# Rescheduling the hand-over from the last attention pair to the feed-forward phase, and the order of the final down-projection matmuls

A Trainium2 kernel in raw Bass, reviewed for correctness before it was run.

## The reference

~~~python
import numpy as np
import jax
import jax.numpy as jnp
def _softmax(x, axis=-1):
    return jax.nn.softmax(x, axis=axis)
def _gelu(x):
    return jax.nn.gelu(x, approximate=True)
def _silu(x):
    return jax.nn.silu(x)
def _sigmoid(x):
    return jax.nn.sigmoid(x)
def _layernorm(x, axis=-1, eps=1e-05):
    m = jnp.mean(x, axis=axis, keepdims=True)
    v = jnp.var(x, axis=axis, keepdims=True)
    return (x - m) / jnp.sqrt(v + eps)
def _scatter_add(tgt, idx, src, axis=0):
    return tgt.at[idx].add(src)
def _segment_sum(src, seg, n):
    return jax.ops.segment_sum(src, seg, n)
kernel_name = 'mk_seq_preln_d1_jaxref_r2_746ca2'
def setup_inputs(seed: int=0):
    np.random.seed(seed)
    _w = jnp.asarray
    def _L0_attn_setup():
        import jax, jax.numpy as jnp
        import numpy as np
        B, S, E, H = (2, 1024, 512, 16)
        HD = E // H
        LAMBDA_INIT = 0.8
        EPS = 1e-06
        key = jax.random.key(seed)
        ks = jax.random.split(key, 8)
        return {'x': jax.random.normal(ks[0], (B, S, E), dtype=jnp.float32), 'w_qkv': jax.random.normal(ks[1], (E, 3 * E), dtype=jnp.float32) * E ** (-0.5), 'wo': jax.random.normal(ks[2], (E, E), dtype=jnp.float32) * E ** (-0.5), 'lambda_q1': jax.random.normal(ks[3], (HD,), dtype=jnp.float32) * 0.1, 'lambda_q2': jax.random.normal(ks[4], (HD,), dtype=jnp.float32) * 0.1, 'lambda_k1': jax.random.normal(ks[5], (HD,), dtype=jnp.float32) * 0.1, 'lambda_k2': jax.random.normal(ks[6], (HD,), dtype=jnp.float32) * 0.1, 'norm_w': jnp.ones((H, HD), dtype=jnp.float32)}
    _L0_attn_in = _L0_attn_setup()
    def _L0_ffn_setup():
        import jax, jax.numpy as jnp
        import numpy as np
        def _bitlinear(x, w_latent):
            scale = jax.lax.stop_gradient(jnp.clip(jnp.mean(jnp.abs(w_latent), axis=1, keepdims=True), 1e-05, None))
            tern = jnp.clip(jnp.round(w_latent / scale), -1.0, 1.0)
            w = w_latent + jax.lax.stop_gradient(tern - w_latent)
            return x @ (w * scale).T
        key = jax.random.key(seed)
        ks = jax.random.split(key, 6)
        dim, hidden, rank = (512, 2048, 16)
        B, S = (4, 2048)
        x = jax.random.normal(ks[0], (B, S, dim), dtype=jnp.float32)
        w_fc = 0.02 * jax.random.normal(ks[1], (hidden, dim), dtype=jnp.float32)
        w_proj = 0.02 * jax.random.normal(ks[2], (dim, hidden), dtype=jnp.float32)
        u = 0.02 * jax.random.normal(ks[3], (hidden, rank), dtype=jnp.float32)
        v = 0.02 * jax.random.normal(ks[4], (rank, dim), dtype=jnp.float32)
        fast_b = jax.random.normal(ks[5], (rank, rank), dtype=jnp.float32)
        gate = jnp.float32(0.05)
        return {'x': x, 'fast_b': fast_b, 'w_fc': w_fc, 'w_proj': w_proj, 'u': u, 'v': v, 'gate': gate}
    _L0_ffn_in = _L0_ffn_setup()
    _d = {'L0_attn_x': _L0_attn_in['x'], 'L0_attn_w_qkv': _L0_attn_in['w_qkv'], 'L0_attn_wo': _L0_attn_in['wo'], 'L0_attn_lambda_q1': _L0_attn_in['lambda_q1'], 'L0_attn_lambda_q2': _L0_attn_in['lambda_q2'], 'L0_attn_lambda_k1': _L0_attn_in['lambda_k1'], 'L0_attn_lambda_k2': _L0_attn_in['lambda_k2'], 'L0_attn_norm_w': _L0_attn_in['norm_w'], 'L0_ffn_fast_b': _L0_ffn_in['fast_b'], 'L0_ffn_w_fc': _L0_ffn_in['w_fc'], 'L0_ffn_w_proj': _L0_ffn_in['w_proj'], 'L0_ffn_u': _L0_ffn_in['u'], 'L0_ffn_v': _L0_ffn_in['v'], 'L0_ffn_gate': _L0_ffn_in['gate']}
    _x0 = _d['L0_attn_x']
    _d['L0_attn_x'] = jax.random.normal(jax.random.fold_in(jax.random.key(seed), 1), (8, 1024, 512), dtype=_x0.dtype)
    del _x0
    return _d
def reference(L0_attn_x, L0_attn_w_qkv, L0_attn_wo, L0_attn_lambda_q1, L0_attn_lambda_q2, L0_attn_lambda_k1, L0_attn_lambda_k2, L0_attn_norm_w, L0_ffn_fast_b, L0_ffn_w_fc, L0_ffn_w_proj, L0_ffn_u, L0_ffn_v, L0_ffn_gate):
    def _L0_attn_ref(x, w_qkv, wo, lambda_q1, lambda_q2, lambda_k1, lambda_k2, norm_w):
        import jax, jax.numpy as jnp
        import numpy as np
        B, S, E, H = (2, 1024, 512, 16)
        HD = E // H
        LAMBDA_INIT = 0.8
        EPS = 1e-06
        b, s, e = x.shape
        qkv = x @ w_qkv
        q, k, v = jnp.split(qkv, 3, axis=-1)
        def to_heads(t):
            return t.reshape(b, s, H, HD).transpose(0, 2, 1, 3)
        q, k, v = (to_heads(q), to_heads(k), to_heads(v))
        q1, q2 = jnp.split(q, 2, axis=-1)
        k1, k2 = jnp.split(k, 2, axis=-1)
        scale = 1.0 / jnp.sqrt(jnp.asarray(HD, dtype=x.dtype))
        a1 = jax.nn.softmax(jnp.einsum('bhsd,bhtd->bhst', q1, k1) * scale, axis=-1)
        a2 = jax.nn.softmax(jnp.einsum('bhsd,bhtd->bhst', q2, k2) * scale, axis=-1)
        lam = jnp.exp(jnp.dot(lambda_q1, lambda_k1)) - jnp.exp(jnp.dot(lambda_q2, lambda_k2)) + LAMBDA_INIT
        a = a1 - lam * a2
        out = jnp.einsum('bhst,bhtd->bhsd', a, v)
        rms = jnp.sqrt(jnp.mean(out * out, axis=-1, keepdims=True) + EPS)
        out_n = out / rms * norm_w[None, :, None, :] * (1.0 - LAMBDA_INIT)
        out_cat = out_n.reshape(b, H * s, HD)
        out_final = out_cat.transpose(0, 2, 1).reshape(b, s, e)
        return out_final @ wo
    def _L0_ffn_ref(x, fast_b, w_fc, w_proj, u, v, gate):
        import jax, jax.numpy as jnp
        import numpy as np
        def _bitlinear(x, w_latent):
            scale = jax.lax.stop_gradient(jnp.clip(jnp.mean(jnp.abs(w_latent), axis=1, keepdims=True), 1e-05, None))
            tern = jnp.clip(jnp.round(w_latent / scale), -1.0, 1.0)
            w = w_latent + jax.lax.stop_gradient(tern - w_latent)
            return x @ (w * scale).T
        h = _bitlinear(x, w_fc) + gate * (x @ v.T @ fast_b.T @ u.T)
        r = jnp.maximum(h, 0.0)
        return _bitlinear(r * r, w_proj)
    x = L0_attn_x
    x = x + _L0_attn_ref(_layernorm(x, axis=-1), L0_attn_w_qkv, L0_attn_wo, L0_attn_lambda_q1, L0_attn_lambda_q2, L0_attn_lambda_k1, L0_attn_lambda_k2, L0_attn_norm_w)
    x = x + _L0_ffn_ref(_layernorm(x, axis=-1), L0_ffn_fast_b, L0_ffn_w_fc, L0_ffn_w_proj, L0_ffn_u, L0_ffn_v, L0_ffn_gate)
    return x
_drawn_inputs = setup_inputs
def setup_inputs(seed=0):
    import zlib
    import numpy as np
    out = dict(_drawn_inputs(seed))
    spreads = {'L0_attn_norm_w': (1.0, 0.2)}
    factors = {'L0_attn_lambda_q1': 2.892,
     'L0_attn_lambda_k1': 5.667,
     'L0_attn_lambda_k2': 3.179,
     'L0_ffn_fast_b': 8.0,
     'L0_ffn_u': 8.0,
     'L0_ffn_v': 8.0}
    for name, (base, spread) in spreads.items():
        noise = np.random.default_rng([zlib.crc32(name.encode()), seed]).standard_normal(out[name].shape)
        drawn = base * np.exp(spread * noise) if base else spread * noise
        out[name] = jnp.asarray(drawn.astype(out[name].dtype))
    for name, factor in factors.items():
        out[name] = (out[name] * factor).astype(out[name].dtype)
    return out
~~~

## The kernel before

This version passed the check below.

Parts that the change does not touch are left out, as marked.

~~~python
import numpy as np
import concourse.bass as bass
from concourse import mybir
from contextlib import ExitStack
F32 = mybir.dt.float32
FR = mybir.dt.float32r
BF16 = mybir.dt.bfloat16
I32 = mybir.dt.int32
ALU = mybir.AluOpType
ACT = mybir.ActivationFunctionType
AX = mybir.AxisListType
B, S, E, H, HD = 8, 1024, 512, 16, 32
HID, RANK = 2048, 16
NP = H // 2
G = 16 * NP
SCALE = float(1.0 / np.sqrt(np.float32(HD)))
LAMBDA_INIT = 0.8
SAFE, TINY = 41.0, 2.0 ** -10
RING, NPB = 2, 4
NPAIR = B * NP
NSLOT = 16 * NPAIR
NC = 2 * B
NB2 = B * S // 512
TILES = (0, 4, 1, 5, 2, 6, 3, 7)
PIECES = {0: (0, 0, 6), 1: (0, 6, 12), 2: (1, 0, 8), 3: (1, 8, 12), 4: (2, 0, 6), 5: (2, 6, 12)}
UP_PIECES = {0: ((0, 0, 6),), 1: ((0, 6, 9), (1, 0, 3)), 2: ((1, 3, 9),), 3: ((2, 0, 6),), 4: ((2, 6, 9), (3, 0, 3)),
             5: ((3, 3, 9),)}
TILE_BANK = (6, 7, 6)
ORDER = ((0, 1, 8, 2, 3, 9, 4, 5, 10, 6, 7, 11), (0, 1, 8, 2, 3, 4, 5, 6, 7, 9, 10, 11))
STG = 8
FIRST_TURN = (6, 5)
ROWS = 50
LOWP = NPAIR - NP
UPP = LOWP + 1
NUP = 4 * (NPAIR - UPP)
MAGIC = 12582912.0
UNIT_AT = (7, 9, 11, 12)
TURN_P, SUM_P, PROJ_P = 1, 17, 33
def n_half(gg, c):
    return 2 * gg + c + 1
def n_add(P, j, t):
    return (2 * P + j) * 7 + max(t, 1)
def rows_bank(n, k):
    return 6 + k % 2
def sum_bank(P, j):
    return 6 if j == 0 and P >= UPP else 7
def tile_of(m):
    return 2 * m if m < 4 else 2 * (m - 4) + 1
def kind_of(T):
    C, i = divmod(T, 12)
    return C, ORDER[C % 2][i]
def shift_bank(P):
    return 0 if P else 4
def turned(P):
    return min(12 + P, 4 * NC + 8)
def part_of(P):
    return (P // 4 + 3, P % 4) if P // 4 + 3 < NC + 2 else None
def build(nc, x, wqkv, wo, lq1, lq2, lk1, lk2, norm_w, fast_b, w_fc, w_proj, u, v, gate, out):
    x2d = nc.dram_tensor("x2_scratch", [B * S, E], F32, kind="Internal").ap()
    qsc = nc.dram_tensor("q_scratch", [2, 4, 8, 2, 16, S], F32, kind="Internal").ap()
    ksc = nc.dram_tensor("k_scratch", [2, 4, 8, 2, 16, S], F32, kind="Internal").ap()
    vsc = nc.dram_tensor("v_scratch", [2, NP, 128, 8, 64], F32, kind="Internal").ap()
    rsc = nc.dram_tensor("r_scratch", [NUP, 128, 512], F32, kind="Internal").ap()
    tna = nc.dram_tensor("t_scratch", [4, 128, HID], BF16, kind="Internal").ap()
    ttd = nc.dram_tensor("tt_scratch", [4, 128, 16, 128], BF16, kind="Internal").ap()
    tpd = nc.dram_tensor("tp_scratch", [128, 16, E], BF16, kind="Internal").ap()
    out_rows = out.rearrange("b s e -> (b s) e")
    with ExitStack() as top:
        ps = top.enter_context(nc.psum_tensor("ps", [128, 8, 512], F32))
        def sem(name):
            return top.enter_context(nc.semaphore(name))
        def sbuf(ctx, name, shape, dt=F32):
            return ctx.enter_context(nc.sbuf_tensor(name, shape, dt))
# ... lines 74 to 113 left out
        with ExitStack() as al:
            tP = sbuf(al, "tP", [128, 16, E], FR)
        xt0 = sbuf(g1, "xt0", [128, 2, 4, 512], FR)
        xin = sbuf(g1, "xin", [128, 4, E])
# ... lines 118 to 142 left out
        with ExitStack() as al:
            hh_ = sbuf(al, "hh_", [128, 3, 512], FR)
            sb2a = sbuf(al, "sb2a", [128, 512])
            with ExitStack() as al2:
# ... lines 147 to 149 left out
        with ExitStack() as al:
            hl_ = sbuf(al, "hl_", [128, 3, 512], FR)
            sb2b = sbuf(al, "sb2b", [128, 512])
            with ExitStack() as al2:
# ... lines 154 to 226 left out
        s_sc, s_exp, s_add, s_pv, s_gpe, s_gdve = (
            sem(n) for n in ("s_sc", "s_exp", "s_add", "s_pv", "s_gpe", "s_gdve"))
        s_sum, s_rln, s_rex, s_pt, s_ot, s_tr, s_raw, s_osq, s_ssq, s_rmln, s_rmex, s_on, s_oth, s_otl, s_owo, s_x2v = (
            sem(n) for n in ("s_sum", "s_rln", "s_rex", "s_pt", "s_ot", "s_tr", "s_raw", "s_osq", "s_ssq", "s_rmln",
                             "s_rmex", "s_on", "s_oth", "s_otl", "s_owo", "s_x2v"))
        s_scl, s_lru, s_fbm, s_dg, s_us, s_mag = (
# ... lines 233 to 236 left out
        s_vp, s_prp, s_rep = (sem(n) for n in ("s_vp", "s_prp", "s_rep"))
        s_yt, s_yh, s_yl, s_zp, s_za, s_zv, s_up, s_rb, s_sb, s_hh, s_hl, s_dn, s_dfin, s_fo, s_res = (
            sem(n) for n in ("s_yt", "s_yh", "s_yl", "s_zp", "s_za", "s_zv", "s_up", "s_rb", "s_sb", "s_hh", "s_hl",
                             "s_dn", "s_dfin", "s_fo", "s_res"))
        def stage(Q):
            return stp[:, (Q + 6) % STG] if Q < 16 else stg[:, Q % 2]
        def stage_v(V):
            return stg[:, 1, 0, :].bitcast(F32) if V == 7 else vsg[:, V % 2, :]
        def stored(e, Q):
            if Q < 16:
# ... lines 247 to 253 left out
        def x_chunk(C):
            if C >= NC:
                return x2d[(C - NC) * 512:(C - NC + 1) * 512, :].rearrange("(t p) e -> p t e", p=128)
            return x[C // 2, (C % 2) * 512:(C % 2) * 512 + 512, :].rearrange("(t p) e -> p t e", p=128)
        def xhi(C):
            return xt1[:, 0] if C % 2 else xt0[:, 0]
        def xlo(C):
            return xt1[:, 1] if C % 2 else xt0[:, 1]
        def y_parts(n):
            return (xhi(n), xlo(n)) if n < 2 else (yh[:, n % 2], yl[:, n % 2])
        def gpsimd_program(e):
            e.memset(ident[:], 0.0).then_inc(s_pool, 1)
# ... lines 266 to 309 left out
            pool_load_projection(e, 3)
            for P in range(UPP, LOWP + 4):
                pool_part_apply(e, P)
            e.wait_ge(s_xt, 4 * NC + 8)
# ... lines 314 to 320 left out
            for r in range(2):
                e.wait_ge(s_rbs[r], 16 * (NUP // 2))
            e.wait_ge(s_scl, 8 + 6)
            for n in range(4):
                e.tensor_scalar(dg[:, n, :], ident[:], scp[:, 0, n:n + 1], None, ALU.mult).then_inc(s_dg, 1)
            for uu in range(7, NUP):
                pool_load_up(e, uu)
            for rt in range(2):
                add_residual(e, NB2 - 1, rt)
        def n_magnitudes(v):
            return 23 * (v // 8) + 3 * (v % 8) + 2
        def pool_magnitudes(e, v):
            i, a = divmod(v, 8)
# ... lines 334 to 363 left out
        def pool_load_projection(e, g):
            e.dma_start(tP[:, 4 * g:4 * g + 4, :].rearrange("p k n -> p (k n)"),
                        tpd[:, 4 * g:4 * g + 4, :].rearrange("p k n -> p (k n)")).then_inc(s_tPl, 16)
        def pool_part_apply(e, P):
# ... lines 368 to 383 left out
        def sync_store_qk(e, b, c, i):
# ... lines 385 to 388 left out
            if c == 0 and b >= 2:
                last = (b - 2) * NP + 2 * (m % 4)
                e.wait_ge(s_ring[last % 2], 128 * (last // 2 + 1))
                e.wait_ge(s_ring[(last + 1) % 2], 128 * ((last + 1) // 2 + 1))
            for part in range(2):
                e.dma_start(sc[:, part, :, c * 512:(c + 1) * 512], stage(Q)[:, part, :].bitcast(F32)) \
                    .then_inc(s_stp[Q % STG] if Q < 16 else s_stg[Q % 2], 16)
# ... lines 396 to 431 left out
        def sync_load_v(e, P, half):
            b, q = divmod(P, NP)
            r, t0 = P % RING, 4 * half
            V = (2 * b + half) * 4 + 3
# ... lines 436 to 498 left out
        def sync_store_up(e, uu):
            e.wait_ge(s_rb, uu + 1)
            e.dma_start(rsc[uu], rbs[:, uu % 2, :]).then_inc(s_rbs[uu % 2], 16)
        def sync_post(e, X, d):
            if not 0 <= X < NPAIR:
                return
            b, p = divmod(X, NP)
            if d == 13:
# ... lines 507 to 516 left out
        def sync_rows(e, n):
            e.wait_ge(s_x2, 16 * NP * (n // 2 + 1))
            if n >= 3:
                e.wait_ge(s_res, 4 * (n - 2))
            elif n == 1:
                e.wait_ge(s_owo, NPAIR)
            else:
# ... lines 524 to 526 left out
        def sync_out(e, n, rt):
            if n < NB2 - 1:
                e.wait_ge(s_res, 4 * n + rt + 1)
            elif rt < 2:
                e.wait_ge(s_rep, rt + 1)
            else:
# ... lines 533 to 535 left out
        def sync_program(e):
# ... lines 537 to 539 left out
            e.dma_start(gatec, gate.partition_broadcast(128)).then_inc(s_small, 16)
            for i, l in enumerate((lq1, lk1, lq2, lk2)):
                e.dma_start(lam[:, i, :], l.partition_broadcast(128)).then_inc(s_small, 16)
            for i in range(4):
# ... lines 544 to 563 left out
            for P in range(NPAIR):
                w, more = P // 4, 3 * P + 24 < 24 * B
                for d in range(8):
# ... lines 567 to 592 left out
                    if d == 1 and P == LOWP:
                        sync_low_rank_v(e)
                    if P >= UPP and d in (2, 3, 5, 6):
                        sync_store_up(e, 4 * (P - UPP) + (2, 3, 5, 6).index(d))
                    sync_posts(e, P, d)
            sync_rows(e, 2)
# ... lines 599 to 605 left out
            for rt in range(4):
                sync_out(e, 0, rt)
            for n in range(NB2):
                if n >= 2:
                    for rt in range(4):
                        sync_out(e, n - 1, rt)
                    if n + 1 < NB2:
                        sync_rows(e, n + 1)
            for rt in range(4):
                sync_out(e, NB2 - 1, rt)
            for rt in range(4):
                e.wait_ge(s_out[rt], 16 * NB2)
        def pe_turn(e, C, k, bk):
            e.wait_ge(s_lnv, 16 * (C + 1))
# ... lines 620 to 635 left out
        def pe_tile(e, T, bk, n0, n1):
# ... lines 637 to 639 left out
            for n in range(n0, n1):
                k, part = divmod(n, 3)
                if T == 0 and part == 0:
                    e.wait_ge(s_wl, k + 1)
                if i == 0 and part == 0 and C < 3:
                    e.wait_ge(s_xtl, 4 * C + k + 1)
                elif i == 0 and n == 0:
                    e.wait_ge(s_xtl, 4 * C + 4)
                w = (wqh, wql, wqh)[part]
                xx = (xhi(C), xhi(C), xlo(C))[part]
                if i < 8:
                    m0 = TILES[i] * 128
# ... lines 652 to 670 left out
        def load_flag(e, b):
            e.wait_ge(s_flv, 6 * b + 5)
            return e.value_load(fl[0:1, 0:1], min_val=0, max_val=8)
        def pe_shift(e, flag, P):
            r, base_pe, base_dve, b0 = P % RING, 33 * P, 34 * P, shift_bank(P)
# ... lines 676 to 696 left out
        def pe_score(e, P, k, c):
# ... lines 698 to 701 left out
            if gg:
                e.wait_ge(s_exp, n_half(gg - 1, c))
            elif c == 0:
                e.wait_ge(s_ql, 16)
                e.wait_ge(s_v, 8)
# ... lines 707 to 711 left out
        def pe_pv(e, gg):
# ... lines 713 to 719 left out
            if t == 0:
# ... lines 721 to 724 left out
                if j == 0:
                    e.wait_ge(s_xtl, turned(P))
                elif P:
                    e.wait_ge(s_osq, P)
            for hh in range(2):
# ... lines 730 to 732 left out
                                   pr[:, sl, c, hh, :], start=(t == 0), stop=(t == 7), skip_group_check=True)
            ins.then_inc(s_pv, 1)
        def pe_sum(e, X, j):
            e.wait_ge(s_add, n_add(X, j, 7))
            if j == 0:
                e.wait_ge(s_rln, 2 * X)
                if 3 * X + 24 < 24 * B:
                    tile_read(e, 3 * X + 25)
                elif X >= UPP:
                    e.wait_ge(s_rb, 4 * (X - UPP) + 3)
            else:
                e.wait_ge(s_rln, 2 * X + 1)
                if X >= 2:
                    e.wait_ge(s_x2v, X - 1)
            for hh in range(2):
                for c in range(2):
                    c4 = 2 * hh + c
                    t = e.matmul(ps[32 * c4:32 * c4 + 32, sum_bank(X, j), :], ones[:],
                                 acc[:, j, (2 * c + hh) * 512:(2 * c + hh + 1) * 512], start=True, stop=True,
                                 skip_group_check=True)
            t.then_inc(s_sum, 1)
        def pe_post(e, X, d):
            if not 0 <= X < NPAIR:
                return
            if d == 3:
                e.wait_ge(s_ot, X + 1)
                for kk in range(4):
                    t = e.transpose(ps[:, 5, kk * 128:(kk + 1) * 128], ot[:, kk * 128:(kk + 1) * 128], ident[:])
                t.then_inc(s_tr, 1)
            if d in (14, 15):
                if d == 14:
                    e.wait_ge(s_otl, X + 1)
                    if X >= NPAIR - 2:
                        e.wait_ge(s_rln, 2 * NPAIR)
                    elif X + 2 >= UPP:
                        e.wait_ge(s_rb, 4 * (X + 2 - UPP) + 4)
                    else:
                        e.wait_ge(s_rln, 2 * X + 5)
                    e.wait_ge(s_wol, 1)
                    if X:
                        e.wait_ge(s_x2v, X)
                for kk in range(2 * d - 28, 2 * d - 26):
                    for i, (o_, w_) in enumerate(((oth, woh), (oth, wol), (otl, woh))):
                        t = e.matmul(ps[:, 7, :], o_[:, kk, :], w_[:, kk, :], start=(kk == 0 and i == 0),
                                     stop=(kk == 3 and i == 2))
                if d == 15:
# ... lines 779 to 794 left out
        def pe_early_up(e, P, a, n0, n1):
            uu = 4 * (P - UPP) + a
            n, i = divmod(uu, 16)
            if n0 == 0:
                if a == 0 and P == UPP:
                    e.wait_ge(s_za, 2)
                    e.wait_ge(s_zv, 2)
                    e.wait_ge(s_w2v, 4)
                elif a == 0:
                    e.wait_ge(s_rln, 2 * P - 1)
                    if P == UPP + 4:
                        e.wait_ge(s_za, 4)
                        e.wait_ge(s_zv, 4)
                elif a == 1:
                    e.wait_ge(s_rln, 2 * P)
                else:
                    e.wait_ge(s_rb, uu - 1)
                if i % 4 == 0 and n == 0:
                    e.wait_ge(s_tTl[i // 4], 16)
                if i == 0:
                    e.wait_ge(s_xtl, 4 * NC + 4 * (n + 1))
            pe_up(e, n, i, 6 + a % 2, n0, n1)
        def pe_late_up(e, n, i):
            uu = n * 16 + i
            if uu >= NUP + 2:
                e.wait_ge(s_rb, uu - 1)
            elif uu == NUP:
                e.wait_ge(s_pt, 2 * NPAIR - 1)
            else:
                e.wait_ge(s_osq, NPAIR)
            if i == 0:
                e.wait_ge(s_yl, 4 * (n - 1))
            pe_up(e, n, i, 4 + uu % 2, 0, 9)
        def pe_down(e, n, i):
            uu = n * 16 + i
            e.wait_ge(s_hl, uu + 1)
            if uu == 0:
                e.wait_ge(s_exp, 2 * NSLOT)
                e.wait_ge(s_tPl, 16 * 4)
            for rt in range(4):
                if i == 0 and n:
                    e.wait_ge(s_fo, 4 * (n - 1) + rt + 1)
                for part, h_ in enumerate((hh_, hl_)):
                    t = e.matmul(ps[:, rt, :], h_[:, uu % 3, rt * 128:(rt + 1) * 128], tP[:, i, :],
                                 start=(i == 0 and part == 0), stop=(i == 15 and part == 1))
                if i == 15:
                    t.then_inc(s_dfin, 1)
            if i < 15:
                t.then_inc(s_dn, 1)
        def pe_turn_rows(e, n, k):
            q = n - 2
            e.wait_ge(s_lnv, 16 * (3 + q + 1))
            if k >= 2:
                e.wait_ge(s_yl, 4 * q + k - 1)
            elif q:
                e.wait_ge(s_zv, 2 * n)
                e.wait_ge(s_za, 2 * n)
                e.wait_ge(s_yl, 4 * q)
            elif k:
                e.wait_ge(s_x2v, NPAIR)
            else:
# ... lines 856 to 859 left out
        def pe_low_rank(e, n):
# ... lines 861 to 864 left out
            if n == 0:
                e.wait_ge(s_vtv, 1)
            elif n == 1:
                e.wait_ge(s_rln, 2 * (LOWP + 4) + 1)
            i = 0
            for k in range(4):
# ... lines 871 to 888 left out
            if n == 0:
                e.wait_ge(s_utv, 1)
                e.wait_ge(s_fbm, 8)
            else:
                e.wait_ge(s_w2v, n)
            for t4 in range(4):
                i = 4 * n + t4
                t = e.matmul(ps[:, 6, t4 * 128:(t4 + 1) * 128], fbm[:, i % 8, :], ut[:, i // 8, :], start=True, stop=True)
            t.then_inc(s_w2p, 1)
        def pe_row_scales(e):
            e.wait_ge(s_pool, 12)
            e.wait_ge(s_dg, 4)
            e.wait_ge(s_rln, 2 * NPAIR - 1)
            e.matmul(ps[:, 6, :], on1[:], dg[:].rearrange("p a n -> p (a n)"), start=True, stop=True).then_inc(s_prp, 1)
        def tensor_program(e):
            e.wait_ge(s_pool, 7)
            for k in range(4):
                pe_turn(e, 0, k, k)
            for T in range(24):
                C, i = divmod(T, 12)
                if T >= 4:
                    tile_read(e, T - 4)
                else:
                    e.wait_ge(s_xtl, T + 1)
                if T == 21:
# ... lines 914 to 927 left out
            for P in range(NPAIR):
                q = P % NP
                for d in range(8):
# ... lines 931 to 944 left out
                    if d in PIECES and 3 * P + 24 < 24 * B:
                        a, n0, n1 = PIECES[d]
                        T = 24 + 3 * P + a
                        if n0 == 0:
                            if a == 1:
                                e.wait_ge(s_rln, 2 * P)
                                e.wait_ge(s_flv, 5)
                                e.wait_ge(s_xtl, 12)
                            elif a == 2:
                                tile_read(e, T - 2)
                                if q == NP - 1:
                                    e.wait_ge(s_flv, 6 * (P // NP + 1) + 5)
                            elif P:
                                tile_read(e, T - 1)
                            else:
                                e.wait_ge(s_xtl, 12)
                        pe_tile(e, T, TILE_BANK[a], n0, n1)
                    if P >= UPP and d in UP_PIECES:
                        for a, n0, n1 in UP_PIECES[d]:
                            pe_early_up(e, P, a, n0, n1)
# ... lines 965 to 977 left out
                            flag = load_flag(e, P // NP + 1)
                    if d == 6 and part_of(P):
                        pe_part(e, P)
                    pe_posts(e, P, d)
                    if d == 5 and P + 1 < NPAIR:
                        pe_shift(e, flag, P + 1)
                    pe_score(e, P, k + 1, 1)
                    if gg + 2 < NSLOT:
                        pe_score(e, (gg + 2) // 16, (gg + 2) % 16, 0)
            pe_pv(e, NSLOT - 3)
            pe_pv(e, NSLOT - 2)
            pe_pv(e, NSLOT - 1)
            pe_sum(e, NPAIR - 1, 1)
            for n in range(NB2):
                for i in range(16):
                    if 16 * n + i >= NUP:
                        pe_late_up(e, n, i)
                    if n == NB2 - 1 and i >= 14:
                        if i == 15:
                            pe_down(e, n, 13)
                            pe_down(e, n, 14)
                    elif i:
                        pe_down(e, n, i - 1)
                    elif n:
                        pe_down(e, n - 1, 15)
                    if n == 0 and i == 8:
                        pe_row_scales(e)
                    if n == 0 and i in (3, 10):
                        pe_post(e, NPAIR - 2 + i // 10, 14)
                        pe_post(e, NPAIR - 2 + i // 10, 15)
                    if n == 0 and i == 4:
                        pe_post(e, NPAIR - 1, 3)
                    if 1 <= n < NB2 - 1:
                        if i in (10, 12):
                            for k in range(i - 10, i - 8):
                                pe_turn_rows(e, n + 1, k)
                        if i == 14:
                            pe_low_rank(e, n + 1)
            pe_down(e, NB2 - 1, 15)
        def act_ln(e, C, mv_, ln_, rs_):
            e.wait_ge(s_lnv, 16 * C + 8)
            e.activation(ln_[:, 0:4], mv_[:, :, 1], ACT.Ln, bias=eps5).then_inc(s_lna, 1)
            e.wait_ge(s_lna, 2 * C + 1)
            e.activation(rs_[:, 0:4], ln_[:, 0:4], ACT.Exp, scale=-0.5).then_inc(s_lna, 1)
        def act_turn(e, C, k, bk):
            e.wait_ge(s_xt, 4 * C + k + 1)
            if C >= 2 and k == 0:
                e.wait_ge(s_tile, 12 * (C - 1))
            e.activation(xhi(C)[:, k, :], ps[:, bk, :], ACT.Copy).then_inc(s_xth, 1)
        def act_part_ln(e, w):
            e.wait_ge(s_pnv, 8 * w + 5)
# ... lines 1029 to 1038 left out
        def act_tile(e, T, bk):
            C, i = kind_of(T)
            e.wait_ge(s_tile, T + 1)
            if i < 8:
                Q = C * 8 + i
                if Q < 16:
                    if Q == 2:
                        e.wait_ge(s_wl, 8)
                    if Q >= STG:
                        stored(e, Q - STG)
                        e.wait_ge(s_qx, Q - STG + 1)
                elif Q >= 18:
                    stored(e, Q - 2)
                    e.wait_ge(s_qx, Q - 1)
                elif Q == 17:
                    e.wait_ge(s_vsg[1], 16 * 4)
                e.activation(stage(Q)[:, 0, :], ps[:, bk, :], ACT.Copy).then_inc(s_qh, 1)
            else:
                V = 4 * C + i - 8
# ... lines 1058 to 1060 left out
        def act_exp(e, P, k, c):
# ... lines 1062 to 1064 left out
            if c == 0:
# ... lines 1066 to 1069 left out
                else:
                    for slot in range(2 * gg, 2 * gg + 2):
                        Q = STG + (slot + 2) % STG
# ... lines 1073 to 1075 left out
        def act_sum_ln(e, X, j):
            e.wait_ge(s_sum, 2 * X + j + 1)
            if X:
                e.wait_ge(s_ot, X)
            e.activation(rl[:, j, :], ps[:, sum_bank(X, j), :], ACT.Ln, scale=TINY).then_inc(s_rln, 1)
        def act_sum_exp(e, X, j):
            e.wait_ge(s_rln, 2 * X + j + 1)
            e.activation(rl[:, j, :], rl[:, j, :], ACT.Exp, scale=-1.0).then_inc(s_rex, 1)
        def act_post(e, X, d, half):
            if not 0 <= X < NPAIR:
                return
            if d == 1 and half == 0:
                act_sum_ln(e, X, 1)
# ... lines 1089 to 1139 left out
        def act_early_relu(e, P, a):
            uu = 4 * (P - UPP) + a
            e.wait_ge(s_up, uu + 1)
            if uu >= 2:
# ... lines 1144 to 1146 left out
            e.activation(rbs[:, uu % 2, :], ps[:, 6 + a % 2, :], ACT.Relu, scale=scf[:, 0, uu % 16:uu % 16 + 1]) \
                .then_inc(s_rb, 1)
        def act_turn_rows(e, n, k):
            e.wait_ge(s_yt, 4 * (n - 2) + k + 1)
# ... lines 1151 to 1161 left out
        def scalar_program(e):
# ... lines 1163 to 1192 left out
            for P in range(NPAIR):
                w, more = P // 4, 3 * P + 24 < 24 * B
                for d in range(8):
# ... lines 1196 to 1213 left out
                    if d == 7 and P in (LOWP, LOWP + 4):
                        act_low_rank(e, (P - LOWP) // 4)
                    if P >= UPP and d in (1, 2, 4, 5):
                        act_early_relu(e, P, (1, 2, 4, 5).index(d))
                    act_posts(e, P, d, 1)
                    act_exp(e, P, k + 1, 1)
            for n in range(NB2):
                for i in range(16):
                    uu = n * 16 + i
                    if uu >= NUP:
                        e.wait_ge(s_up, uu + 1)
                        if uu >= NUP + 2:
                            e.wait_ge(s_sb, uu - 1)
                        e.activation(rb[:, uu % 2, :], ps[:, 4 + uu % 2, :], ACT.Relu, scale=scf[:, 0, i:i + 1]) \
                            .then_inc(s_rb, 1)
                    else:
                        e.wait_ge(s_rbl[uu % 4], 16 * (uu // 4 + 1))
                        if uu >= 2:
                            e.wait_ge(s_hl, uu - 1)
                        e.activation(sb2[uu % 2][:], rbl[:, uu % 4, :], ACT.Square).then_inc(s_sb, 1)
                    e.wait_ge(s_sb, uu + 1)
                    if uu >= 3:
                        wait_down(e, uu - 3)
                    e.activation(hh_[:, uu % 3, :], sb2[uu % 2][:], ACT.Copy).then_inc(s_hh, 1)
                    if uu == 0:
                        act_post(e, NPAIR - 2, 8, 1)
                    if uu == 1:
                        act_post(e, NPAIR - 1, 1, 0)
                    if uu == 6:
                        act_post(e, NPAIR - 1, 4, 0)
                        act_post(e, NPAIR - 1, 4, 1)
                    if uu == 7:
                        act_post(e, NPAIR - 1, 6, 1)
                    if uu == 8:
                        act_post(e, NPAIR - 1, 8, 1)
                    if uu == 11:
                        act_ln(e, 3, mv2, ln2, rs2)
                    if 1 <= n < NB2 - 1:
                        if i == 6 and n > 1:
                            act_ln(e, 3 + n - 1, mv2, ln2, rs2)
# ... lines 1254 to 1258 left out
        def wait_down(e, uu):
            n, i = divmod(uu, 16)
            if i == 15:
                e.wait_ge(s_dfin, 4 * n + 4)
            else:
                e.wait_ge(s_dn, 15 * n + i + 1)
# ... lines 1265 to 1285 left out
        def dve_ln_step(e, C, n):
# ... lines 1287 to 1294 left out
            if n < 4:
                dve_stats(e, C, n, xi, st_)
            elif n == 4:
                dve_gather(e, C, st_, mv_)
            elif n == 6:
                dve_newton(e, C, mv_, ln_, rs_)
            elif n > 6:
                if n == 7 and C > 3:
                    e.wait_ge(s_yt, 4 * (C - 3))
# ... lines 1304 to 1338 left out
        def dve_low(e, T, bk):
            C, i = kind_of(T)
            if i < 8:
                Q = C * 8 + i
# ... lines 1343 to 1389 left out
        def dve_add(e, P, k):
            gg, j, t = 16 * P + k, k // 8, k % 8
            if t == 0:
                return
            sl = gg % NPB
            e.wait_ge(s_exp, n_half(gg, 1))
# ... lines 1396 to 1405 left out
            e.tensor_tensor(acc[:, j, :], old, new, ALU.add).then_inc(s_add, 1)
        def dve_post(e, X, d, half):
            if not 0 <= X < NPAIR:
                return
            p = X % NP
            if d == 1 and half == 0:
# ... lines 1412 to 1438 left out
            if d == 15 and half == 2:
                e.wait_ge(s_owo, X + 1)
                e.wait_ge(s_xr, 16 * (X + 1))
                e.scalar_tensor_tensor(out=xr[:], in0=ps[:, 7, :], scalar=nw[:, p:p + 1], in1=xr[:], op0=ALU.mult,
                                       op1=ALU.add).then_inc(s_x2v, 1)
        def dve_posts(e, P, d, half):
            for a in range(3, 0, -1):
                dve_post(e, P - a, 8 * (a - 1) + d, half)
        def dve_sum(e, X):
            e.wait_ge(s_rex, 2 * X + 1)
# ... lines 1449 to 1485 left out
        def vector_program(e):
# ... lines 1487 to 1530 left out
                    flag = load_flag(e, 0)
                    dve_shift(e, flag, 0)
            e.wait_ge(s_woh, 1)
            e.tensor_tensor(wol[:], wos, woh[:], ALU.subtract).then_inc(s_wol, 1)
            for P in range(NPAIR):
                w, q, more = P // 4, P % NP, 3 * P + 24 < 24 * B
                for d in range(8):
                    for half in range(2):
                        if (d, half) == (6, 1) and part_of(P):
                            dve_turn_part(e, P)
                        if d == 5 and half == 0:
                            dve_sum(e, P)
                        dve_posts(e, P, d, half)
                        if d in (1, 3, 5) and half == 1 and more:
                            dve_low(e, 24 + 3 * P + d // 2, TILE_BANK[d // 2])
                        if (d, half) in ((2, 1), (4, 0), (6, 0)) and more:
                            dve_bound(e, 24 + 3 * P + d // 2 - 1)
                        if (d, half) == (0 if P else 1, 1) and P < 4 * (NC - 1) - 3:
                            dve_part_stats(e, P)
                        if P % 4 == 0 and part_of(P):
                            if (d, half) == (1 if P else 2, 0):
                                dve_part_gather(e, w)
                            if (d, half) == (4, 0):
                                dve_part_newton(e, w)
                        if q == NP - 1 and P + 1 < NPAIR and (d, half) in ((1, 1), (2, 1), (3, 1)):
                            dve_flag(e, P // NP + 1, d - 1)
                        if SUM_P < P <= PROJ_P and (P - SUM_P) % 4 == 0 and (d, half) == (0, 1):
                            dve_projection_sum(e, (P - SUM_P) // 4 - 1)
                            if P == PROJ_P:
                                dve_projection_scale(e)
                        if P == PROJ_P + 20 and (d, half) == (3, 0):
                            dve_low_rank_u(e)
                        if d == 7 and half == 1:
                            dve_post(e, P - 2, 15, 2)
                        if P == LOWP and (d, half) == (1, 0):
                            e.wait_ge(s_utp, 1)
                            stored(e, 8 * NC - 2)
                            stored(e, 8 * NC - 1)
                            e.tensor_copy(ut[:].rearrange("p g n -> p (g n)"), ps[:, 6, 0:256]).then_inc(s_utv, 1)
                        if P == LOWP and 2 <= d < 6 and half == 1:
                            dve_low_rank_weights(e, d - 2)
                        if P == LOWP and (d, half) == (6, 1):
                            dve_low_rank_v(e)
                        if P in (LOWP, LOWP + 4) and (d, half) == (7, 1):
                            dve_low_rank(e, (P - LOWP) // 4)
# ... lines 1576 to 1580 left out
            for n in range(NB2):
                for i in range(16):
                    uu = n * 16 + i
                    if uu >= NUP:
                        e.wait_ge(s_rb, uu + 1)
                        e.wait_ge(s_hh, uu - 1)
                        e.tensor_tensor(sb2[uu % 2][:], rb[:, uu % 2, :], rb[:, uu % 2, :], ALU.mult).then_inc(s_sb, 1)
                    if i == 0 and n:
                        for rt in range(2):
                            dve_finish(e, n - 1, rt)
                    e.wait_ge(s_hh, uu + 1)
                    e.tensor_tensor(hl_[:, uu % 3, :], sb2[uu % 2][:], hh_[:, uu % 3, :], ALU.subtract) \
                        .then_inc(s_hl, 1)
                    if uu == 0:
                        dve_post(e, NPAIR - 2, 9, 1)
                    if uu == 1:
                        dve_post(e, NPAIR - 1, 1, 0)
                    if uu == 9:
                        e.wait_ge(s_prp, 1)
                        e.tensor_copy(prow[:], ps[:, 6, :]).then_inc(s_prow, 1)
                    if uu == 6:
                        dve_post(e, NPAIR - 1, 5, 1)
                        dve_post(e, NPAIR - 2, 15, 2)
                    if uu == 7:
                        dve_post(e, NPAIR - 1, 7, 1)
                    if uu == 8:
                        dve_post(e, NPAIR - 1, 9, 1)
                    if uu == 13:
                        dve_post(e, NPAIR - 1, 15, 2)
                    if i == 0 and n:
                        for rt in range(2, 4):
# ... lines 1612 to 1615 left out
                    if n == 0 and i >= 9:
                        for s in range(2 * (i - 9), min(2 * (i - 9) + 2, 11)):
                            dve_ln_step(e, 3, s)
                    if 1 <= n < NB2 - 1:
                        if i >= 5 and n > 1:
                            for s in range(3 * (i - 5), min(3 * (i - 5) + 3, 11)):
# ... lines 1622 to 1627 left out
            for rt in range(4):
                dve_finish(e, NB2 - 1, rt)
            for rt in range(2, 4):
                add_residual(e, NB2 - 1, rt)
        def dve_turn_rows(e, n, k):
            e.wait_ge(s_yh, 4 * (n - 2) + k + 1)
# ... lines 1634 to 1638 left out
        def dve_finish(e, n, rt):
            e.wait_ge(s_dfin, 4 * n + rt + 1)
            if n:
                e.wait_ge(s_out[rt], 16 * n)
            else:
                e.wait_ge(s_owo, NPAIR)
            e.tensor_tensor(fo[:, rt, :], ps[:, rt, :], prow[:], ALU.mult).then_inc(s_fo, 1)
        def add_residual(e, n, rt):
            e.wait_ge(s_fo, 4 * n + rt + 1)
            if n < 2:
                e.wait_ge(s_x2l[n + 1], 16)
            last = n == NB2 - 1 and rt < 2
            e.tensor_tensor(fo[:, rt, :], fo[:, rt, :], x2[(n + 1) % 3][:, rt, :], ALU.add).then_inc(s_rep if last else s_res, 1)
        with nc.Block() as block:
# ... lines 1653 to 1657 left out
_INS = ['L0_attn_x', 'L0_attn_w_qkv', 'L0_attn_wo', 'L0_attn_lambda_q1', 'L0_attn_lambda_q2', 'L0_attn_lambda_k1',
        'L0_attn_lambda_k2', 'L0_attn_norm_w', 'L0_ffn_fast_b', 'L0_ffn_w_fc', 'L0_ffn_w_proj', 'L0_ffn_u', 'L0_ffn_v',
        'L0_ffn_gate']
_OUTS = [((B, S, E), 'float32')]
def kernel(**inputs):
# ... lines 1663 to 1668 left out
    for name in _INS:
        a = _np.ascontiguousarray(inputs[name])
        arrays[f"in_{name}_dram"] = a
        args.append(nc.dram_tensor(f"in_{name}_dram", a.shape, _mybir.dt.from_np(a.dtype), kind="ExternalInput").ap())
    for i, (shape, dtype) in enumerate(_OUTS):
        dt = _mybir.dt.from_np(_np.dtype(dtype))
        args.append(nc.dram_tensor(f"out_{i}_dram", shape, dt, kind="ExternalOutput").ap())
    build(nc, *args)
    r = _run(nc, [arrays], core_ids=[0])
    got = tuple(r.results[0][f"out_{i}_dram"] for i in range(len(_OUTS)))
    return got[0]
~~~

## The change

The change shortens the stretch where the last attention pair drains while the feed-forward matmuls start. The last pair's second softmax sum moves from PSUM bank 7 to bank 6, so it no longer waits for the output-projection result in bank 7 to be read, and the first late up-projection runs ahead of it. Several ACT and DVE post steps of pairs 61 and 62 are delayed so that the first feed-forward squares and splits start sooner. At the very end the last two down-projection steps are interleaved by row tile, so that the first output tiles finish early.

~~~diff
--- before.py
+++ after.py
@@ -42,9 +42,9 @@
     return (2 * P + j) * 7 + max(t, 1)
 def rows_bank(n, k):
     return 6 + k % 2
 def sum_bank(P, j):
-    return 6 if j == 0 and P >= UPP else 7
+    return 6 if P == NPAIR - 1 or j == 0 and P >= UPP else 7
 def tile_of(m):
     return 2 * m if m < 4 else 2 * (m - 4) + 1
 def kind_of(T):
     C, i = divmod(T, 12)
@@ -741,9 +741,9 @@
                 elif X >= UPP:
                     e.wait_ge(s_rb, 4 * (X - UPP) + 3)
             else:
                 e.wait_ge(s_rln, 2 * X + 1)
-                if X >= 2:
+                if 2 <= X < NPAIR - 1:
                     e.wait_ge(s_x2v, X - 1)
             for hh in range(2):
                 for c in range(2):
                     c4 = 2 * hh + c
@@ -762,9 +762,9 @@
             if d in (14, 15):
                 if d == 14:
                     e.wait_ge(s_otl, X + 1)
                     if X >= NPAIR - 2:
-                        e.wait_ge(s_rln, 2 * NPAIR)
+                        e.wait_ge(s_rb, NUP)
                     elif X + 2 >= UPP:
                         e.wait_ge(s_rb, 4 * (X + 2 - UPP) + 4)
                     else:
                         e.wait_ge(s_rln, 2 * X + 5)
@@ -825,22 +825,24 @@
             if i == 0:
                 e.wait_ge(s_yl, 4 * (n - 1))
             pe_up(e, n, i, 4 + uu % 2, 0, 9)
         def pe_down(e, n, i):
-            uu = n * 16 + i
-            e.wait_ge(s_hl, uu + 1)
-            if uu == 0:
+            if 16 * n + i == 0:
                 e.wait_ge(s_exp, 2 * NSLOT)
                 e.wait_ge(s_tPl, 16 * 4)
             for rt in range(4):
-                if i == 0 and n:
-                    e.wait_ge(s_fo, 4 * (n - 1) + rt + 1)
-                for part, h_ in enumerate((hh_, hl_)):
-                    t = e.matmul(ps[:, rt, :], h_[:, uu % 3, rt * 128:(rt + 1) * 128], tP[:, i, :],
-                                 start=(i == 0 and part == 0), stop=(i == 15 and part == 1))
-                if i == 15:
-                    t.then_inc(s_dfin, 1)
-            if i < 15:
+                pe_down_rows(e, n, i, rt)
+        def pe_down_rows(e, n, i, rt):
+            uu = n * 16 + i
+            e.wait_ge(s_hl, uu + 1)
+            if i == 0 and n:
+                e.wait_ge(s_fo, 4 * (n - 1) + rt + 1)
+            for part, h_ in enumerate((hh_, hl_)):
+                t = e.matmul(ps[:, rt, :], h_[:, uu % 3, rt * 128:(rt + 1) * 128], tP[:, i, :],
+                             start=(i == 0 and part == 0), stop=(i == 15 and part == 1))
+            if i == 15:
+                t.then_inc(s_dfin, 1)
+            elif rt == 3:
                 t.then_inc(s_dn, 1)
         def pe_turn_rows(e, n, k):
             q = n - 2
             e.wait_ge(s_lnv, 16 * (3 + q + 1))
@@ -897,9 +899,9 @@
             t.then_inc(s_w2p, 1)
         def pe_row_scales(e):
             e.wait_ge(s_pool, 12)
             e.wait_ge(s_dg, 4)
-            e.wait_ge(s_rln, 2 * NPAIR - 1)
+            e.wait_ge(s_rln, 2 * NPAIR)
             e.matmul(ps[:, 6, :], on1[:], dg[:].rearrange("p a n -> p (a n)"), start=True, stop=True).then_inc(s_prp, 1)
         def tensor_program(e):
             e.wait_ge(s_pool, 7)
             for k in range(4):
@@ -986,17 +988,19 @@
                         pe_score(e, (gg + 2) // 16, (gg + 2) % 16, 0)
             pe_pv(e, NSLOT - 3)
             pe_pv(e, NSLOT - 2)
             pe_pv(e, NSLOT - 1)
+            pe_late_up(e, NUP // 16, NUP % 16)
             pe_sum(e, NPAIR - 1, 1)
             for n in range(NB2):
                 for i in range(16):
-                    if 16 * n + i >= NUP:
+                    if 16 * n + i > NUP:
                         pe_late_up(e, n, i)
                     if n == NB2 - 1 and i >= 14:
                         if i == 15:
                             pe_down(e, n, 13)
-                            pe_down(e, n, 14)
+                            for g, rt in ((14, 0), (14, 1), (14, 2), (15, 0), (15, 1), (14, 3), (15, 2), (15, 3)):
+                                pe_down_rows(e, n, g, rt)
                     elif i:
                         pe_down(e, n, i - 1)
                     elif n:
                         pe_down(e, n - 1, 15)
@@ -1012,9 +1016,8 @@
                             for k in range(i - 10, i - 8):
                                 pe_turn_rows(e, n + 1, k)
                         if i == 14:
                             pe_low_rank(e, n + 1)
-            pe_down(e, NB2 - 1, 15)
         def act_ln(e, C, mv_, ln_, rs_):
             e.wait_ge(s_lnv, 16 * C + 8)
             e.activation(ln_[:, 0:4], mv_[:, :, 1], ACT.Ln, bias=eps5).then_inc(s_lna, 1)
             e.wait_ge(s_lna, 2 * C + 1)
@@ -1234,9 +1237,9 @@
                     e.wait_ge(s_sb, uu + 1)
                     if uu >= 3:
                         wait_down(e, uu - 3)
                     e.activation(hh_[:, uu % 3, :], sb2[uu % 2][:], ACT.Copy).then_inc(s_hh, 1)
-                    if uu == 0:
+                    if uu == 2:
                         act_post(e, NPAIR - 2, 8, 1)
                     if uu == 1:
                         act_post(e, NPAIR - 1, 1, 0)
                     if uu == 6:
@@ -1539,9 +1542,10 @@
                         if (d, half) == (6, 1) and part_of(P):
                             dve_turn_part(e, P)
                         if d == 5 and half == 0:
                             dve_sum(e, P)
-                        dve_posts(e, P, d, half)
+                        if (P, d, half) != (NPAIR - 1, 7, 1):
+                            dve_posts(e, P, d, half)
                         if d in (1, 3, 5) and half == 1 and more:
                             dve_low(e, 24 + 3 * P + d // 2, TILE_BANK[d // 2])
                         if (d, half) in ((2, 1), (4, 0), (6, 0)) and more:
                             dve_bound(e, 24 + 3 * P + d // 2 - 1)
@@ -1559,9 +1563,9 @@
                             if P == PROJ_P:
                                 dve_projection_scale(e)
                         if P == PROJ_P + 20 and (d, half) == (3, 0):
                             dve_low_rank_u(e)
-                        if d == 7 and half == 1:
+                        if d == 7 and half == 1 and P < NPAIR - 1:
                             dve_post(e, P - 2, 15, 2)
                         if P == LOWP and (d, half) == (1, 0):
                             e.wait_ge(s_utp, 1)
                             stored(e, 8 * NC - 2)
@@ -1591,11 +1595,14 @@
                     e.wait_ge(s_hh, uu + 1)
                     e.tensor_tensor(hl_[:, uu % 3, :], sb2[uu % 2][:], hh_[:, uu % 3, :], ALU.subtract) \
                         .then_inc(s_hl, 1)
                     if uu == 0:
+                        dve_post(e, NPAIR - 2, 7, 1)
+                    if uu == 1:
+                        dve_post(e, NPAIR - 3, 15, 2)
+                        dve_post(e, NPAIR - 1, 1, 0)
+                    if uu == 2:
                         dve_post(e, NPAIR - 2, 9, 1)
-                    if uu == 1:
-                        dve_post(e, NPAIR - 1, 1, 0)
                     if uu == 9:
                         e.wait_ge(s_prp, 1)
                         e.tensor_copy(prow[:], ps[:, 6, :]).then_inc(s_prow, 1)
                     if uu == 6:
~~~

## The check

The check is the build for the chip, then a run in the instruction-level simulator with its race detector on. The run must end, and the outputs must be finite and agree with the reference within bounds. The ways it can end:

A. it passes
B. a data race: two accesses to the same memory (SBUF, PSUM or DRAM) that nothing orders, a PSUM bank conflict among them
C. a semaphore race: a wait that different increments can meet, or an increment or clear that is not ordered with a wait and can change what the wait sees
D. deadlock or hang: instructions wait on each other for ever, whether the build finds the cycle, the simulator stops, or the run times out
E. NaN or inf turns up in an output or on the way
F. wrong values: finite, but they differ from the reference by more than the check allows
G. a read of memory that was never written or still holds another tile's data, or an access out of bounds
H. the build refuses the kernel: no space, an operand or instruction that the hardware rules do not allow, or a check of the builder such as low-precision accumulation
I. the chip stops the program with an error

## The review, before the run

Constants: NPAIR = 64, UPP = 57, NUP = 28, NSLOT = 1024, NB2 = 16.

**Bank 6, the riskiest move.** `sum_bank(63, 1)` is now 6, the bank of `sum_bank(63, 0)` and of early ups 24 and 26.
- The j=0 sum waits `s_rb` >= 4*6+3 = 27, so relu 26 has read the bank.
- The j=1 sum waits `s_rln` >= 2*63+1 = 127, so the Ln of j=0 has read it.
- The next writer in PE order is `pe_row_scales`. Its wait was raised from 127 to `2 * NPAIR` = 128, which covers the Ln of j=1.
- `act_sum_ln` takes its bank from the same function, so reader and writer agree.

**Bank 7.** The j=1 sum has left it, so dropping `s_x2v` for X = 63 is sound.
- X = 62 still waits `s_x2v` >= 61 through `2 <= X < NPAIR - 1`.
- `pe_post(62, 14)` now waits `s_rb` >= 28, the read of up 27, which is the last early up in bank 7. It also waits `s_x2v` >= 62, the DVE read of pair 61's projection.
- `pe_post(63, 14)` waits `s_x2v` >= 63.
- The Trainium skill's PSUM page says two engines on one bank and quadrant collide even at different columns. No such overlap is left in bank 7.

**Bank 4.** `pe_late_up(1, 12)` is uu = 28, bank 4, and now follows the last PV directly.
- Its wait `s_pt` >= 127 used to be slack. Two counts per pair make 127 the first count of pair 63, from `dve_sum(63)` in the main loop at d = 5. Its body is not shown, but PV j=0 sharing bank 4 fits `shift_bank`, the `turned(P)` wait and this guard.
- The last `pe_part` is P = 59, and the n = 1 early ups already waited `s_xtl` >= 72.
- No visible write touches bank 4 until relu 28 reads it. Downs use 0–3, the `pe_post` transposes 5, the `pe_turn_rows` transposes 6 and 7, projections 7, row scales 6.
- The operands (`xt1`, `tT`, low-rank parts) were already waited for by ups 0–27.
- `s_up` order holds: 28 first, then the loop's `> NUP`. Up 30 waits `s_rb` >= 29.

**Moved posts, counted.** The skipped `dve_posts` at (63, 7, 1) covers (60, 23), (61, 15, half 1) and (62, 7). The tail lists for pairs 62 and 63 show only (62, 7, 1) does work, and it reappears at uu 0. `dve_post(61, 15, 2)` reappears at uu 1. `s_x2v` still rises in pair order.

**Deadlock.**
- DVE uu 1 needs `s_rex` 128, hence ACT uu 1, `s_sum` 128 and PE's sum. That sum needs only main-loop counts: `s_pt` 127, `s_add` 896, `s_rln` 127.
- ACT uu 2 (`act_post(62, 8, 1)`) needs DVE uu 0. DVE uu 2 (`dve_post(62, 9, 1)`) needs ACT uu 2.
- PE at i = 3 needs `s_hl` 3, then `s_otl` 63 and `s_x2v` 62, all from DVE uu <= 2.
- ACT first waits for a down at uu 3 (`s_dn` >= 1), met at PE i = 1.
- Sync may wait longer for `s_x2v` 62, but the last `sync_store_up` (P = 63, d = 6) precedes it, so the `rbl` loads are not held. No cycle.

**Reused SBUF.** `hh_`, `hl_` and `sb2` share space with earlier tensors. DVE's first split waits `s_hh` 1, after all of ACT's exponentials, hence after every score and PE's `pe_post(61, 15)`. Pair 63's posts already ran among these writes, so the post buffers cannot overlap them. DVE's order (63, 1, 0) before (62, 9, 1) is the steady-state order. ACT's (63, 1, 0) before (62, 8, 1) is new, but `rl[:, 1]` and the `oth` step appear disjoint.

**Final downs.** Each `rt` sees step 14 before 15. `s_dfin` rises in `rt` order, and `s_dn` comes at (14, 3), the last of step 14. The removed trailing `pe_down` is replaced. `hh_` for uu 255 needs only down 252, issued at i = 13. Every bank keeps its accumulation order, so values do not change.

**Least trust:** `pe_late_up` on bank 4 guarded by `s_pt`, since the incrementing code is out of sight.

Chances: A 0.88, B 0.06, C 0.01, D 0.03, E 0.003, F 0.01, G 0.003, H 0.003, I 0.001.
Forecast: A.

## The result

The version failed with a data race.

~~~text
RaceCondition: Single-core race (core 0)
WRITE(sb2a) without proper synchronization with prior op READ(sb2a) which is DVE instruction #2060, but this WRITE is only synchronized with DVE instructions through #2059.
Prior Instruction I-51412 : DVE TensorTensor wait:S[s_hh]>=27 out=[dt.float32r@hl__set+1024:[[1536, 128], [1, 512]]] in=[dt.float32@sb2a_set:[[512, 128], [1, 512]], dt.float32r@hh__set+1024:[[1536, 128], [1, 512]]] op=AluOpType.subtract  update:S[s_hl]++1
Current Instruction I-51421 : DVE TensorTensor wait:S[s_hh]>=27 out=[dt.float32@sb2a_set:[[512, 128], [1, 512]]] in=[dt.float32@rb_set:[[1024, 128], [1, 512]], dt.float32@rb_set:[[1024, 128], [1, 512]]] op=AluOpType.mult  update:S[s_sb]++1
~~~

## The repair

A later version passed the same check. Against the failing version:

~~~diff
--- before.py
+++ after.py
@@ -1582,18 +1582,20 @@
                             flag = load_flag(e, P // NP + 1)
                         if P + 1 < NPAIR and (d, half) == (5, 0):
                             dve_shift(e, flag, P + 1)
             for n in range(NB2):
                 for i in range(16):
                     uu = n * 16 + i
                     if uu >= NUP:
                         e.wait_ge(s_rb, uu + 1)
                         e.wait_ge(s_hh, uu - 1)
+                        if uu == NUP:
+                            e.wait_ge(s_hl, uu - 1)
                         e.tensor_tensor(sb2[uu % 2][:], rb[:, uu % 2, :], rb[:, uu % 2, :], ALU.mult).then_inc(s_sb, 1)
                     if i == 0 and n:
                         for rt in range(2):
                             dve_finish(e, n - 1, rt)
                     e.wait_ge(s_hh, uu + 1)
                     e.tensor_tensor(hl_[:, uu % 3, :], sb2[uu % 2][:], hh_[:, uu % 3, :], ALU.subtract) \
                         .then_inc(s_hl, 1)
                     if uu == 0:
                         dve_post(e, NPAIR - 2, 7, 1)
~~~

## Why

**The two instructions.** The prior one waits `S[s_hh]>=27` and writes `hl__set+1024`. The split waits `e.wait_ge(s_hh, uu + 1)` and writes `hl_[:, uu % 3, :]`, so 27 and slot 2 give uu = 26. It reads `sb2[26 % 2]`, which is `sb2a`, and its completion makes `s_hl` 27. The current one is the multiply with `e.wait_ge(s_hh, uu - 1)`, so 27 gives uu = 28 = `NUP`, the first trip with `uu >= NUP`. It overwrites `sb2a`.

**What DVE itself waits for.** Vector order is split 26, split 27, multiply 28. Program order on DVE does not satisfy the detector; a wait or an explicit drain must show that split 26 has finished. The multiply waits only `e.wait_ge(s_rb, uu + 1)` = 29 and `s_hh` 27. Neither names `s_hl`, so the proof has to arrive through other engines.

**The old chain.** Before the change, PE issued up 28 at n = 1, i = 12. On the preceding trip, i = 11, it had issued `pe_down(e, n, i - 1)` for uu 26, which waits `e.wait_ge(s_hl, uu + 1)` = 27. So `s_up` 29 implied `s_hl` 27. Relu 28 waits `s_up` 29 and raises `s_rb` to 29, and the multiply inherited the completion of split 26.

**The break.** `pe_late_up(e, NUP // 16, NUP % 16)` now stands before the whole n loop, before any `pe_down`. The value `s_up` 29 says nothing about `s_hl` any more. What remains is ACT's own history. At uu 27 it waits `e.wait_ge(s_hl, uu - 1)` = 26, so `s_rb` 29 proves split 25 and not split 26. This fits the message, which puts the known point one short, at #2059 against #2060. That #2059 is split 25 cannot be counted out, because some lines of the vector loop are left out.

**Why only uu 28.** From uu 29 on, ACT's copy of trip uu - 1 has waited `e.wait_ge(s_sb, uu + 1)`, which is `s_sb` = uu. That increment came from the DVE multiply of trip uu - 1, which stands after split uu - 2 in vector order. Relu uu follows that copy, so `s_rb` carries the proof. At uu 28 the matching increment, `s_sb` 28, comes from ACT's own `ACT.Square` of trip 27 and tells nothing of DVE. Up 29 also stayed in the loop, after `pe_down` of uu 27.

**The repair.** `if uu == NUP:` with `e.wait_ge(s_hl, uu - 1)` makes the multiply of trip 28 wait for `s_hl` 27, which is the completion of split 26. This is a real wait on the last reader's own increment, so it cures the missing order rather than hiding it. It cannot deadlock, since split 26 stands earlier in the same program. One trip suffices, by the paragraph above.

**What has nothing to do with it.** The repair leaves every other hunk alone: bank 6 for the last sum, the moved ACT and DVE posts, `pe_row_scales`, and the interleaved final downs. The later version passed with all of them, so they are not at fault under this check.

**Not settled.** The runs do not show whether the old kernel was ordered only through `pe_down` of uu 26. It is the one path visible in the printed lines that reaches `s_hl` 27 in time.

## On a chip

Harm on a chip seems unlikely but was not measured. The Trainium skill's page "VectorE: DVE Perf Modes" says that a next op does not start until the pipe empties, but also that one that is not held starts earlier; in its measured read-after-write hazard one intervening DVE op was enough; here split 27 stands between the read and the overwrite, but this is a write after a read, which that page did not measure. What the run shows is that the checker objects to an order no semaphore proves.

## The review in hindsight

The review picked out the right instruction and the wrong memory. Its least-trusted place was "`pe_late_up` on bank 4 guarded by `s_pt`", and there it checked the bank, the operands of up 28, "`s_up` order holds: 28 first, then the loop's `> NUP`", and the wait of up 30.

It saw that the `s_pt` guard of the moved matmul had been slack before, but it asked this for the bank and the operands of up 28. It did not ask which waits of PE at the old place later consumers on other engines had relied on. One of them was `s_hl` 27, in the `pe_down` of uu 26 one trip before.

Following `s_up` 29 forward would have shown the fault. Relu 28 raises `s_rb` to 29, and the DVE multiply of uu 28 then overwrites `sb2[0]` with no wait on `s_hl`. Its only waits, `e.wait_ge(s_rb, uu + 1)` and `e.wait_ge(s_hh, uu - 1)`, stand in the printed kernel. So does the ACT wait that reaches only `s_hl` 26.

The paragraph "Reused SBUF" treated `sb2` only as space shared with earlier tensors, and never as a two-slot buffer rewritten every second trip. Letter B got 0.06.

## What to carry to other kernels

When an instruction is hoisted past waits on its engine, list the waits it used to stand behind; its semaphore carried them to every later consumer. For each consumer of that semaphore, direct or through another engine's semaphore (here `s_up` to `s_rb`), check whether a buffer's reuse was ordered only through the lost wait, same-engine overwrites included. Look hardest at the first trip after a hand-over, where an increment changes its producing engine (here `s_sb` from ACT to DVE), because the steady-state chain may not hold there yet.
